# Padding of the routed-row regions: from whole regions ahead of the scatters to one sub-tile at each expert's end

A Trainium2 kernel in raw Bass, reviewed for correctness before it was run.

## The reference

~~~python
import numpy as np
import jax
import jax.numpy as jnp
def _softmax(x, axis=-1):
    return jax.nn.softmax(x, axis=axis)
def _gelu(x):
    return jax.nn.gelu(x, approximate=True)
def _silu(x):
    return jax.nn.silu(x)
def _sigmoid(x):
    return jax.nn.sigmoid(x)
def _layernorm(x, axis=-1, eps=1e-05):
    m = jnp.mean(x, axis=axis, keepdims=True)
    v = jnp.var(x, axis=axis, keepdims=True)
    return (x - m) / jnp.sqrt(v + eps)
def _scatter_add(tgt, idx, src, axis=0):
    return tgt.at[idx].add(src)
def _segment_sum(src, seg, n):
    return jax.ops.segment_sum(src, seg, n)
kernel_name = 'mk_lm_tower_d1_tok_ids512_r4_e95f8c'
def setup_inputs(seed: int=0):
    np.random.seed(seed)
    _w = jnp.asarray
    def _rec_inputs():
        import jax
        import jax.numpy as jnp
        _rk = jax.random.key(seed)
        x = jax.random.randint(jax.random.fold_in(_rk, 1), (32, 512), 0, 64, jnp.int32)
        return x
    x = _rec_inputs()
    def _L0_tok_setup():
        import jax, jax.numpy as jnp
        import numpy as np
        B, S, H = (8, 2048, 128)
        VOCAB = 25000
        NGRAM_NS = (3, 4, 5, 6, 7, 8)
        def _ngram_hash(bytes_seq, n, vocab):
            b, s = bytes_seq.shape
            L = s - n + 1
            ngrams = jnp.stack([bytes_seq[:, j:j + L] for j in range(n)], axis=-1)
            weights = jnp.power(jnp.float32(256.0), jnp.arange(n, dtype=jnp.float32))
            hash_values = jnp.sum(ngrams.astype(jnp.float32) * weights, axis=-1)
            return (hash_values % vocab).astype(jnp.int32)
        key = jax.random.key(seed)
        ks = jax.random.split(key, 6)
        bytes_input = jax.random.randint(ks[0], (B, S), 0, 64, dtype=jnp.int32)
        byte_emb = jax.random.normal(ks[1], (64, H), dtype=jnp.float32) * 0.02
        ngram_emb = jax.random.normal(ks[2], (6, VOCAB, H), dtype=jnp.float32) * 0.02
        ngram_gates = jnp.ones((6,), dtype=jnp.float32)
        lim = 1.0 / np.sqrt(2 * H)
        W_enc = jax.random.uniform(ks[3], (H, 2 * H), dtype=jnp.float32, minval=-lim, maxval=lim)
        b_enc = jax.random.uniform(ks[4], (H,), dtype=jnp.float32, minval=-lim, maxval=lim)
        return {'bytes_input': bytes_input, 'byte_emb': byte_emb, 'ngram_emb': ngram_emb, 'ngram_gates': ngram_gates, 'W_enc': W_enc, 'b_enc': b_enc}
    _L0_tok_all = _L0_tok_setup()
    _L0_tok_in = {k: v for k, v in _L0_tok_all.items() if k in ('byte_emb', 'ngram_emb', 'ngram_gates', 'W_enc', 'b_enc')}
    del _L0_tok_all
    def _L0_attn_setup():
        import jax, jax.numpy as jnp
        import numpy as np
        H, HEADS, LAYERS = (128, 4, 3)
        HD = H // HEADS
        FFN = 4 * H
        B, S = (4, 512)
        EPS = 1e-05
        SCALE_BASE = 512.0
        GAMMAS = (1.0 - np.exp(np.linspace(np.log(1.0 / 32.0), np.log(1.0 / 512.0), HEADS))).astype(np.float32)
        def _xpos(x, downscale):
            L, d = (x.shape[-2], x.shape[-1])
            half = d // 2
            s = (jnp.arange(half, dtype=jnp.float32) + 0.4 * d) / (1.4 * d)
            pos = jnp.arange(L, dtype=jnp.float32)
            scale = s[None, :] ** (pos[:, None] / SCALE_BASE)
            inv_freq = 1.0 / 10000.0 ** (jnp.arange(half, dtype=jnp.float32) / half)
            ang = pos[:, None] * inv_freq[None, :]
            if downscale:
                scale = 1.0 / scale
            sin_s = jnp.repeat(jnp.sin(ang) * scale, 2, axis=-1)
            cos_s = jnp.repeat(jnp.cos(ang) * scale, 2, axis=-1)
            x1, x2 = (x[..., 0::2], x[..., 1::2])
            rot = jnp.stack([-x2, x1], axis=-1).reshape(x.shape)
            return x * cos_s + rot * sin_s
        def _layernorm(x, w, b):
            m = x.mean(-1, keepdims=True)
            v = ((x - m) ** 2).mean(-1, keepdims=True)
            return (x - m) / jnp.sqrt(v + EPS) * w + b
        def _decay_mask(L):
            n = jnp.arange(L)
            nm = n[:, None] - n[None, :]
            g = jnp.asarray(GAMMAS)
            return jnp.where((nm >= 0)[None], g[:, None, None] ** jnp.maximum(nm, 0)[None], 0.0)
        def _msr(X, WQ, WK, WV, WG, WO, gnw, gnb, D):
            Q = _xpos(jnp.einsum('bsh,nhd->bnsd', X, WQ), False)
            K = _xpos(jnp.einsum('bsh,nhd->bnsd', X, WK), True)
            V = jnp.einsum('bsh,nhd->bnsd', X, WV)
            A = jnp.einsum('bnsd,bntd->bnst', Q, K) * D[None]
            Y = jnp.einsum('bnst,bntd->bnsd', A, V)
            Y = jnp.transpose(Y, (0, 2, 1, 3))
            m = Y.mean(-1, keepdims=True)
            v = ((Y - m) ** 2).mean(-1, keepdims=True)
            Yn = ((Y - m) / jnp.sqrt(v + EPS)).reshape(X.shape[0], X.shape[1], H) * gnw + gnb
            G = X @ WG
            return G * jax.nn.sigmoid(G) * Yn @ WO
        def _reference_tuple_inner(X, WQ, WK, WV, WG, WO, gn_w, gn_b, ln1_w, ln1_b, ln2_w, ln2_b, ffn_w1, ffn_b1, ffn_w2, ffn_b2):
            D = _decay_mask(X.shape[1])
            for l in range(LAYERS):
                Y = _msr(_layernorm(X, ln1_w[l], ln1_b[l]), WQ[l], WK[l], WV[l], WG[l], WO[l], gn_w[l], gn_b[l], D) + X
                Hn = _layernorm(Y, ln2_w[l], ln2_b[l])
                X = jax.nn.gelu(Hn @ ffn_w1[l] + ffn_b1[l], approximate=False) @ ffn_w2[l] + ffn_b2[l] + Y
            return (X, jnp.einsum('bsh,bth->bst', X, X))
        key = jax.random.key(seed)
        ks = jax.random.split(key, 10)
        rn = lambda k, shape, sc: jax.random.normal(k, shape, jnp.float32) * sc
        return {'X': rn(ks[0], (B, S, H), 1.0), 'WQ': rn(ks[1], (LAYERS, HEADS, H, HD), 1.0 / H), 'WK': rn(ks[2], (LAYERS, HEADS, H, HD), 1.0 / H), 'WV': rn(ks[3], (LAYERS, HEADS, H, HD), 1.0 / H), 'WG': rn(ks[4], (LAYERS, H, H), 1.0 / H), 'WO': rn(ks[5], (LAYERS, H, H), 1.0 / H), 'gn_w': jnp.ones((LAYERS, H), jnp.float32), 'gn_b': jnp.zeros((LAYERS, H), jnp.float32), 'ln1_w': jnp.ones((LAYERS, H), jnp.float32), 'ln1_b': jnp.zeros((LAYERS, H), jnp.float32), 'ln2_w': jnp.ones((LAYERS, H), jnp.float32), 'ln2_b': jnp.zeros((LAYERS, H), jnp.float32), 'ffn_w1': rn(ks[6], (LAYERS, H, FFN), (2.0 / (H + FFN)) ** 0.5), 'ffn_b1': jnp.zeros((LAYERS, FFN), jnp.float32), 'ffn_w2': rn(ks[7], (LAYERS, FFN, H), (2.0 / (H + FFN)) ** 0.5), 'ffn_b2': jnp.zeros((LAYERS, H), jnp.float32)}
    _L0_attn_all = _L0_attn_setup()
    _L0_attn_in = {k: v for k, v in _L0_attn_all.items() if k in ('WQ', 'WK', 'WV', 'WG', 'WO', 'gn_w', 'gn_b', 'ln1_w', 'ln1_b', 'ln2_w', 'ln2_b', 'ffn_w1', 'ffn_b1', 'ffn_w2', 'ffn_b2')}
    del _L0_attn_all
    def _L0_ffn_setup():
        import jax, jax.numpy as jnp
        import numpy as np
        B, N, D, E = (8, 2048, 128, 8)
        H = 2 * D
        key = jax.random.key(seed)
        ks = jax.random.split(key, 7)
        s = 0.02
        return {'x': jax.random.normal(ks[0], (B, N, D), dtype=jnp.float32), 'W1': jax.random.normal(ks[1], (E, D, H), dtype=jnp.float32) * s, 'b1': jnp.zeros((E, H), dtype=jnp.float32), 'W2': jax.random.normal(ks[2], (E, H, D), dtype=jnp.float32) * s, 'b2': jnp.zeros((E, D), dtype=jnp.float32), 'Wg': jax.random.normal(ks[3], (D, E), dtype=jnp.float32) * s, 'bg': jnp.zeros((E,), dtype=jnp.float32)}
    _L0_ffn_all = _L0_ffn_setup()
    _L0_ffn_in = {k: v for k, v in _L0_ffn_all.items() if k in ('W1', 'b1', 'W2', 'b2', 'Wg', 'bg')}
    del _L0_ffn_all
    return {'x': x, 'L0_tok_byte_emb': _L0_tok_in['byte_emb'], 'L0_tok_ngram_emb': _L0_tok_in['ngram_emb'], 'L0_tok_ngram_gates': _L0_tok_in['ngram_gates'], 'L0_tok_W_enc': _L0_tok_in['W_enc'], 'L0_tok_b_enc': _L0_tok_in['b_enc'], 'L0_attn_WQ': _L0_attn_in['WQ'], 'L0_attn_WK': _L0_attn_in['WK'], 'L0_attn_WV': _L0_attn_in['WV'], 'L0_attn_WG': _L0_attn_in['WG'], 'L0_attn_WO': _L0_attn_in['WO'], 'L0_attn_gn_w': _L0_attn_in['gn_w'], 'L0_attn_gn_b': _L0_attn_in['gn_b'], 'L0_attn_ln1_w': _L0_attn_in['ln1_w'], 'L0_attn_ln1_b': _L0_attn_in['ln1_b'], 'L0_attn_ln2_w': _L0_attn_in['ln2_w'], 'L0_attn_ln2_b': _L0_attn_in['ln2_b'], 'L0_attn_ffn_w1': _L0_attn_in['ffn_w1'], 'L0_attn_ffn_b1': _L0_attn_in['ffn_b1'], 'L0_attn_ffn_w2': _L0_attn_in['ffn_w2'], 'L0_attn_ffn_b2': _L0_attn_in['ffn_b2'], 'L0_ffn_W1': _L0_ffn_in['W1'], 'L0_ffn_b1': _L0_ffn_in['b1'], 'L0_ffn_W2': _L0_ffn_in['W2'], 'L0_ffn_b2': _L0_ffn_in['b2'], 'L0_ffn_Wg': _L0_ffn_in['Wg'], 'L0_ffn_bg': _L0_ffn_in['bg']}
def reference(x, L0_tok_byte_emb, L0_tok_ngram_emb, L0_tok_ngram_gates, L0_tok_W_enc, L0_tok_b_enc, L0_attn_WQ, L0_attn_WK, L0_attn_WV, L0_attn_WG, L0_attn_WO, L0_attn_gn_w, L0_attn_gn_b, L0_attn_ln1_w, L0_attn_ln1_b, L0_attn_ln2_w, L0_attn_ln2_b, L0_attn_ffn_w1, L0_attn_ffn_b1, L0_attn_ffn_w2, L0_attn_ffn_b2, L0_ffn_W1, L0_ffn_b1, L0_ffn_W2, L0_ffn_b2, L0_ffn_Wg, L0_ffn_bg):
    import jax
    import jax.numpy as jnp
    def _L0_tok_ref(bytes_input, byte_emb, ngram_emb, ngram_gates, W_enc, b_enc):
        import jax, jax.numpy as jnp
        import numpy as np
        B, S, H = (8, 2048, 128)
        VOCAB = 25000
        NGRAM_NS = (3, 4, 5, 6, 7, 8)
        def _ngram_hash(bytes_seq, n, vocab):
            b, s = bytes_seq.shape
            L = s - n + 1
            ngrams = jnp.stack([bytes_seq[:, j:j + L] for j in range(n)], axis=-1)
            weights = jnp.power(jnp.float32(256.0), jnp.arange(n, dtype=jnp.float32))
            hash_values = jnp.sum(ngrams.astype(jnp.float32) * weights, axis=-1)
            return (hash_values % vocab).astype(jnp.int32)
        b, s = bytes_input.shape
        byte_embeds = byte_emb[bytes_input]
        acc = jnp.zeros((b, s, H), dtype=byte_embeds.dtype)
        for i, n in enumerate(NGRAM_NS):
            idx = _ngram_hash(bytes_input, n, VOCAB)
            e = ngram_emb[i][idx]
            gate = jax.nn.sigmoid(ngram_gates[i])
            scaled = e / jnp.float32(n) * gate
            acc = acc.at[:, :s - n + 1].add(scaled)
        ngram_mean = acc / jnp.float32(len(NGRAM_NS))
        combined = jnp.concatenate([byte_embeds, ngram_mean], axis=-1)
        encoded = jnp.einsum('bsd,hd->bsh', combined, W_enc) + b_enc
        return encoded
    def _L0_attn_ref(X, WQ, WK, WV, WG, WO, gn_w, gn_b, ln1_w, ln1_b, ln2_w, ln2_b, ffn_w1, ffn_b1, ffn_w2, ffn_b2):
        import jax, jax.numpy as jnp
        import numpy as np
        H, HEADS, LAYERS = (128, 4, 3)
        HD = H // HEADS
        FFN = 4 * H
        B, S = (4, 512)
        EPS = 1e-05
        SCALE_BASE = 512.0
        GAMMAS = (1.0 - np.exp(np.linspace(np.log(1.0 / 32.0), np.log(1.0 / 512.0), HEADS))).astype(np.float32)
        def _xpos(x, downscale):
            L, d = (x.shape[-2], x.shape[-1])
            half = d // 2
            s = (jnp.arange(half, dtype=jnp.float32) + 0.4 * d) / (1.4 * d)
            pos = jnp.arange(L, dtype=jnp.float32)
            scale = s[None, :] ** (pos[:, None] / SCALE_BASE)
            inv_freq = 1.0 / 10000.0 ** (jnp.arange(half, dtype=jnp.float32) / half)
            ang = pos[:, None] * inv_freq[None, :]
            if downscale:
                scale = 1.0 / scale
            sin_s = jnp.repeat(jnp.sin(ang) * scale, 2, axis=-1)
            cos_s = jnp.repeat(jnp.cos(ang) * scale, 2, axis=-1)
            x1, x2 = (x[..., 0::2], x[..., 1::2])
            rot = jnp.stack([-x2, x1], axis=-1).reshape(x.shape)
            return x * cos_s + rot * sin_s
        def _layernorm(x, w, b):
            m = x.mean(-1, keepdims=True)
            v = ((x - m) ** 2).mean(-1, keepdims=True)
            return (x - m) / jnp.sqrt(v + EPS) * w + b
        def _decay_mask(L):
            n = jnp.arange(L)
            nm = n[:, None] - n[None, :]
            g = jnp.asarray(GAMMAS)
            return jnp.where((nm >= 0)[None], g[:, None, None] ** jnp.maximum(nm, 0)[None], 0.0)
        def _msr(X, WQ, WK, WV, WG, WO, gnw, gnb, D):
            Q = _xpos(jnp.einsum('bsh,nhd->bnsd', X, WQ), False)
            K = _xpos(jnp.einsum('bsh,nhd->bnsd', X, WK), True)
            V = jnp.einsum('bsh,nhd->bnsd', X, WV)
            A = jnp.einsum('bnsd,bntd->bnst', Q, K) * D[None]
            Y = jnp.einsum('bnst,bntd->bnsd', A, V)
            Y = jnp.transpose(Y, (0, 2, 1, 3))
            m = Y.mean(-1, keepdims=True)
            v = ((Y - m) ** 2).mean(-1, keepdims=True)
            Yn = ((Y - m) / jnp.sqrt(v + EPS)).reshape(X.shape[0], X.shape[1], H) * gnw + gnb
            G = X @ WG
            return G * jax.nn.sigmoid(G) * Yn @ WO
        def _reference_tuple_inner(X, WQ, WK, WV, WG, WO, gn_w, gn_b, ln1_w, ln1_b, ln2_w, ln2_b, ffn_w1, ffn_b1, ffn_w2, ffn_b2):
            D = _decay_mask(X.shape[1])
            for l in range(LAYERS):
                Y = _msr(_layernorm(X, ln1_w[l], ln1_b[l]), WQ[l], WK[l], WV[l], WG[l], WO[l], gn_w[l], gn_b[l], D) + X
                Hn = _layernorm(Y, ln2_w[l], ln2_b[l])
                X = jax.nn.gelu(Hn @ ffn_w1[l] + ffn_b1[l], approximate=False) @ ffn_w2[l] + ffn_b2[l] + Y
            return (X, jnp.einsum('bsh,bth->bst', X, X))
        return _reference_tuple_inner(X, WQ, WK, WV, WG, WO, gn_w, gn_b, ln1_w, ln1_b, ln2_w, ln2_b, ffn_w1, ffn_b1, ffn_w2, ffn_b2)[0]
    def _L0_ffn_ref(x, W1, b1, W2, b2, Wg, bg):
        import jax, jax.numpy as jnp
        import numpy as np
        B, N, D, E = (8, 2048, 128, 8)
        H = 2 * D
        Bs, Ns, Ds = x.shape
        xf = x.reshape(Bs * Ns, Ds)
        logits = xf @ Wg + bg
        idx = jnp.argmax(logits, axis=-1)
        out = jnp.zeros_like(xf)
        num_experts = W1.shape[0]
        for e in range(num_experts):
            h = jax.nn.relu(xf @ W1[e] + b1[e])
            y = h @ W2[e] + b2[e]
            out = jnp.where((idx == e)[:, None], y, out)
        return out.reshape(Bs, Ns, Ds)
    h = _L0_tok_ref(x, L0_tok_byte_emb, L0_tok_ngram_emb, L0_tok_ngram_gates, L0_tok_W_enc, L0_tok_b_enc)
    h = h + _L0_attn_ref(_layernorm(h, axis=-1), L0_attn_WQ, L0_attn_WK, L0_attn_WV, L0_attn_WG, L0_attn_WO, L0_attn_gn_w, L0_attn_gn_b, L0_attn_ln1_w, L0_attn_ln1_b, L0_attn_ln2_w, L0_attn_ln2_b, L0_attn_ffn_w1, L0_attn_ffn_b1, L0_attn_ffn_w2, L0_attn_ffn_b2)
    h = h + _L0_ffn_ref(_layernorm(h, axis=-1), L0_ffn_W1, L0_ffn_b1, L0_ffn_W2, L0_ffn_b2, L0_ffn_Wg, L0_ffn_bg)
    return h
_drawn_inputs = setup_inputs
def setup_inputs(seed=0):
    import zlib
    import numpy as np
    out = dict(_drawn_inputs(seed))
    spreads = {'L0_tok_ngram_gates': (1.0, 0.6),
     'L0_attn_gn_w': (1.0, 0.6),
     'L0_attn_gn_b': (0.0, 0.8),
     'L0_attn_ln1_w': (1.0, 0.6),
     'L0_attn_ln1_b': (0.0, 0.8),
     'L0_attn_ln2_w': (1.0, 0.2),
     'L0_attn_ln2_b': (0.0, 0.1),
     'L0_attn_ffn_b1': (0.0, 0.1),
     'L0_attn_ffn_b2': (0.0, 0.1),
     'L0_ffn_b1': (0.0, 0.493),
     'L0_ffn_b2': (0.0, 0.1),
     'L0_ffn_bg': (0.0, 0.1)}
    factors = {'L0_tok_ngram_emb': 3.587,
     'L0_attn_WQ': 6.827,
     'L0_attn_WK': 6.734,
     'L0_attn_WV': 6.729,
     'L0_attn_WG': 8.0,
     'L0_attn_WO': 7.866}
    for name, (base, spread) in spreads.items():
        noise = np.random.default_rng([zlib.crc32(name.encode()), seed]).standard_normal(out[name].shape)
        drawn = base * np.exp(spread * noise) if base else spread * noise
        out[name] = jnp.asarray(drawn.astype(out[name].dtype))
    for name, factor in factors.items():
        out[name] = (out[name] * factor).astype(out[name].dtype)
    return out
~~~

## The kernel before

This version passed the check below.

Parts that the change does not touch are left out, as marked.

~~~python
from contextlib import ExitStack
import numpy as np
import concourse.bass as bass
from concourse import mybir
F32 = mybir.dt.float32
BF16 = mybir.dt.bfloat16
I32 = mybir.dt.int32
U32 = mybir.dt.uint32
ALU = mybir.AluOpType
ACT = mybir.ActivationFunctionType
AX_X = mybir.AxisListType.X
P = 128
S = 512
CH = S // P
H = 128
HEADS = 4
HD = H // HEADS
LAYERS = 3
FFN = 512
FB = FFN // P
VOCAB = 64
GRAMS = (3, 4, 5, 6, 7, 8)
NG = len(GRAMS)
HASHES = 25000
E = 8
EH = 256
EB = EH // P
DONE = 1 << 20
LATER_GATHERS = (7.05, 12.5, 21.34, 22.17, 59.24, 65.47, 86.1, 94.55, 101.98, 104.91, 113.22, 119.36)
SETUP_AT = {
# ... lines 31 to 38 left out
FIRST_GATHERS = ((-15, -13.75, -12.5, -11.25, -10, -8.75, -7.5, -6.25, -5, -3.75, -2.5, -1.25), (-15, -13.75, -12.5, -11.25, -10, -8.75, -7.5, -6.25, -5, -3.75, -2.5, -1.25), (-15, -13.75, -12.5, -11.25, -10, -8.75, -7.5, -6.25, -5, -3.75, -2.5, -1.25), (-15, -13.75, -12.5, -11.25, -10, -8.75, -7.5, -6.25, -5, -3.75, -2.5, -1.25))
NEXT_GATHERS = ((30, 32.6, 35.2, 37.8, 40.4, 43, 45.6, 48.2, 50.8, 53.4, 56, 58.6), (30, 32.6, 35.2, 37.8, 40.4, 43, 45.6, 48.2, 50.8, 53.4, 56, 58.6), (30, 32.6, 35.2, 37.8, 40.4, 43, 45.6, 48.2, 50.8, 53.4, 56, 58.6), (30, 32.6, 35.2, 37.8, 40.4, 43, 45.6, 48.2, 50.8, 53.4, 56, 58.6))
LAGS = ((0.09, 11.97), (28.45, 40.29))
EARLY = ((-28.98, -2.51), (18.9, 32.82))
CLOSING = ((2.87, 3.04), (0.35, 0.57))
AT = {
# ... lines 45 to 104 left out
FIRST_AT = {
# ... lines 106 to 165 left out
TILE = 512
TC = TILE // P
SETS = 4
SUB = 256
SC = SUB // P
EPS = 1e-5
ROW = H + 4
NORMS = 2 * LAYERS
OWN = NORMS - 1
APART = 0.35
WIDE = H + 1
LT_COLS = 4 * H + WIDE + FFN + FB * WIDE
EXPERT_COLS = EH + EB * H + EB + H
# ... lines 179 to 184 left out
CONST, CONST_COLS = columns([
# ... lines 186 to 189 left out
PARAM, PARAM_COLS = columns([
# ... lines 191 to 193 left out
LW, _ = columns([("qk", 2 * H), ("v", H), ("g", H), ("o", WIDE), ("w1", FFN), ("w2", FB * WIDE)])
EW, _ = columns([("w1", EH), ("w2", EB * H), ("b1", EB), ("b2", H)])
def constants(n_tokens):
# ... lines 197 to 206 left out
    sign = np.tile([-1.0, 1.0], half)
# ... lines 208 to 230 left out
def tower_program(nc, x, gram_table, layer_w, params, consts, expert_w, out):
# ... lines 232 to 240 left out
    slots = nc.dram_tensor("routed_rows", (E * region + TILE, ROW), F32, kind="Internal").ap()
    with ExitStack() as ctx:
        def sb(name, shape, dt=F32):
            return ctx.enter_context(nc.sbuf_tensor(name, shape, dt))
        def sem(name):
            return ctx.enter_context(nc.semaphore(name))
# ... lines 247 to 267 left out
        def param(name, k=None, width=1):
            a = par[:, PARAM[name]]
            return a if k is None else a[:, k * width:(k + 1) * width]
        xi = sb("xi", [P, P + 8], I32)
        mult_i = sb("mult_i", [P, 4], I32)
        idx_all = sb("idx_all", [P, NG, rows], U32)
        grams = two(sb, "grams", [P, NG, CH, H])
        xb = two(sb, "xb", [P, S], I32)
        onehot = two(sb, "onehot", [P, S], BF16)
        h0 = [two(sb, f"h0_{s}", [P, CH, H]) for s in range(2)]
        X0 = two(sb, "X0", [P, CH, WIDE + 1])
        X = two(sb, "X", [P, CH, WIDE + 1])
# ... lines 280 to 292 left out
        V = two(sb, "V", [P, CH, H])
# ... lines 294 to 303 left out
        A = [hid[s][:, :, :, :].rearrange("p h (c x) (y q) -> p h c (x y) q", c=2, q=P) for s in range(2)]
# ... lines 305 to 310 left out
        rstd0 = two(sb, "rstd0", [P, CH])
        row = two(sb, "row", [P, CH, ROW])
        logit = two(sb, "logit", [P, CH, E])
        top = two(sb, "top", [P, CH])
# ... lines 315 to 318 left out
        slot = two(sb, "slot", [P, CH], U32)
        base = sb("base", [P, CH + 1, E])
        def lent(buf, at, shape, dt=F32):
            flat_buf = buf[:, :, :] if len(buf.shape) == 3 else buf[:, :, :, :].rearrange("p a c n -> p (a c) n")
            flat_buf = flat_buf.rearrange("p a n -> p (a n)")
            n = int(np.prod(shape))
            v = flat_buf[:, at:at + n]
            v = v if dt == F32 else v.bitcast(dt)
            return v if len(shape) == 1 else v.rearrange("p (a n) -> p a n", a=shape[0])
        GP = NG * P
        PAIR = 2 * CH
        REST = rows - PAIR
        win = sb("win", [P, 8, rows])
        xf = lent(hid[0], 0, [P + 8])
        def hash_buffers(cols, make):
            n = cols.stop - cols.start
            f = [make(k, [NG, n]) for k in range(5)]
            return dict(cols=cols, n=n, hv=f[0], quot=f[1], limb=f[2:4], quot_i=f[4].bitcast(I32),
                        mod_i=[f[2].bitcast(I32), f[3].bitcast(I32), f[0].bitcast(I32)], lane=make(5, [4, n]))
        pair_hash = lent(hid[0], P + 8, [5 * NG + 4, PAIR])
        rest_hash = [lent(hid[1], 0, [NG, REST]), lent(hid[1], NG * REST, [NG, REST]), sb("rest_limb", [P, NG, REST])]
        spare_hash = lent(qm[1], 0, [2 * NG + 4, REST])
        hashes = [
            hash_buffers(slice(0, PAIR), lambda k, shape: pair_hash[:, k * NG:k * NG + shape[0], :]),
            hash_buffers(slice(PAIR, rows), lambda k, shape: (rest_hash[k][:, :, :] if k < 3
                         else spare_hash[:, (k - 3) * NG:(k - 3) * NG + shape[0], :]))]
        sched = sb("sched", [1, 2, later], I32)
        cnt = sb("cnt", [1, 4, E])
        cnt_i = sb("cnt_i", [1, 2, E], I32)
        cum = sb("cum", [1, E])
        taken = sb("taken", [1, E + 1])
        first_past = sb("first_past", [1, 2 * SETS, E])
        first_sum = sb("first_sum", [1, 2, 2 * SETS])
        first_sched = sb("first_sched", [1, 2, 2 * SETS], I32)
        past = lent(qk[0], 0, [later, E])[0:1]
        pastn = lent(qk[1], 0, [later, E])[0:1]
        tiled = lent(qk[0], later * E, [3, later])[0:1]
        pad = sb("pad", [P, TC, ROW])
        er = [lent(grams[0], j * TC * ROW, [TC, ROW]) for j in range(SETS)]
        ew = [lent(grams[1], j * EXPERT_COLS, [EXPERT_COLS]) for j in range(4)] + \
             [lent(grams[0], SETS * TC * ROW, [EXPERT_COLS])] + \
             [lent(qm[0], j * EXPERT_COLS, [EXPERT_COLS]) for j in range(3)]
        e_id_in = sb("e_id_in", [P, SETS, TC], U32)
        e_id = sb("e_id", [P, SETS, TC], U32)
        exn, exT, ehb, ey = xn + V, xT + zp, sq + [h0[0][0], h0[1][0]], side_n + [h0[0][1], h0[1][1]]
        eh = [hid[j // 2][:, j % 2].rearrange("p (b x) n -> p b (x n)", b=EB) for j in range(SETS)]
        psum = ctx.enter_context(nc.psum_tensor("psum", [P, 8, 512], F32))
        def bank(s, k):
            return psum[:, 4 * s + k, :]
        def chunks(ap):
            return ap.rearrange("p (c n) -> p c n", c=CH)
        s_con, s_par, s_lw, s_x = sem("con_loaded"), sem("par_loaded"), sem("lw_loaded"), sem("x_loaded")
        s_v = sem("vector_steps_done")
        s_pool = sem("gpsimd_steps_done")
        s_p = sem("setup_gpsimd_steps")
        s_gate_t = sem("gate_tanh_ready")
        s_hash_i = sem("hash_sum_ready")
        s_hash_f = sem("setup_vector_steps")
        s_hash_T = sem("setup_tensor_steps")
        BYTES_CAST, PAIR_MOD, PAIR_QUOT, PAIR_IDX, FIRST_SETUP, REST_MOD, REST_QUOT, REST_IDX, SETUP_1, SETUP_2, FIRST_TILES, SCHEDULED = range(1, 13)
        waits_passed = sem("waits_passed")
        g_done = halves("grams_gathered")
        x_in = two(sem, "bytes_loaded")
        hot = two(sem, "onehot_ready")
        acc_step = halves("gram_sum_steps")
        accT_p = two(sem, "gram_sum_transposed")
        accT_s = two(sem, "gram_sum_copied")
        h0_p = two(sem, "h0_in_psum")
        h0_s = two(sem, "h0_ready")
        n_ss = halves("norm_square_sums_ready")
        x_s = two(sem, "layer_output_ready")
        x0_s = two(sem, "layer_input_ready")
        x0_mom = two(sem, "embedding_moments_ready")
        x0_scale = two(sem, "embedding_rstd_ready")
        x0_ss = two(sem, "layer_input_square_sums_ready")
# ... lines 394 to 417 left out
        o_p = two(sem, "o_in_psum")
        y1_s = two(sem, "attention_residual_ready")
        f_p = two(sem, "ffn_hidden_in_psum")
        f_s = two(sem, "ffn_hidden_ready")
        ff_p = two(sem, "ffn_out_in_psum")
        r_mom = two(sem, "router_moments_ready")
        r_scale = two(sem, "router_rstd_ready")
        r_n = two(sem, "router_norm_applied")
        rT_p = two(sem, "router_norm_transposed")
        rT_s = two(sem, "router_transpose_ready")
        r_lg = two(sem, "logits_in_psum")
        r_pk = two(sem, "choice_ready")
        r_pos = two(sem, "places_in_psum")
        r_slot = two(sem, "slots_ready")
        r_done = two(sem, "rows_scattered")
        e_pad = two(sem, "regions_padded")
        def each_set(name):
            return [sem(f"{name}{j}") for j in range(SETS)]
        e_in = each_set("rows_loaded")
        e_w = each_set("weights_loaded")
        e_xn = sem("tile_normed")
        e_T = sem("tile_transposed")
        e_xT = sem("tile_transpose_ready")
        e_hp = sem("expert_hidden_in_psum")
        e_hs = sem("expert_hidden_ready")
        e_yp = sem("expert_out_in_psum")
        e_hb = sem("tile_bias_added")
        e_ys = sem("expert_out_ready")
        e_out = each_set("expert_rows_stored")
        block = ctx.enter_context(nc.Block())
        def nth(it, per, k):
            return it * per + (k + 1)
# ... lines 450 to 452 left out
        ATTEND, FEED = 29.8, 14.4
        FIRST, EMBED, ROUTE = 20, 70.6, 62
# ... lines 455 to 465 left out
        def sequences(s, h, attend, feed):
            for it in range(pairs):
                for l in range(LAYERS):
                    yield attend(it, s, l, h), ATTEND
# ... lines 470 to 473 left out
        def beside(s, h, embed, route):
            yield early(embed(0, s, h)), FIRST + ROUTE + LAGS[s][h] - EARLY[s][h]
            for it in range(pairs):
                if it + 1 < pairs:
                    yield embed(it + 1, s, h), EMBED
                    yield route(it, s, h), ROUTE if it + 2 < pairs else ROUTE + EMBED
                else:
                    yield early(route(it, s, h), CLOSING[s][h]), 0
        def spaced(part, name):
            for n, _ in enumerate(part):
                yield SETUP_AT[name][n]
        def main_program(embed, attend, feed, route, *others, setup=None):
            streams = [(s, h, LAGS[s][h]) for s in range(2) for h in range(2)]
            by_progress(*[one_by_one(lag + FIRST, *sequences(s, h, attend, feed)) for s, h, lag in streams],
                        *[one_by_one(EARLY[s][h], *beside(s, h, embed, route)) for s, h, _ in streams],
                        *[one_by_one(EARLY[s][h], *other(s, h)) for s, h, _ in streams for other in others],
                        *([one_by_one(LAGS[0][0], (setup(), 0))] if setup else []))
        def at(name, it, s, h, l=0):
            if it == 0:
                return FIRST_AT[name][2 * s + h][l]
            return AT[name][2 * s + h][l]
        def pads_done(group):
            groups = range(group % 2, group + 1, 2)
            blocks = sum(4 if g == 0 else 2 - (2 * g + 3 > n_tokens // TILE) for g in groups)
            return 16 * (E * blocks + (group % 2 == 0))
        def half_chunks(h):
            return range(2 * h, 2 * h + 2)
        CS = [slice(2 * h, 2 * h + 2) for h in range(2)]
        TS = [slice(2 * h * P, (2 * h + 2) * P) for h in range(2)]
        def wide(ap):
            return ap[:, 0:2 * WIDE].rearrange("p (c n) -> p c n", n=WIDE)
        def bank_a(s, h):
            return bank(s, 2 * h)
        def bank_b(s, h):
            return bank(s, 2 * h + 1)
        @block.sync
        def _(sp):
            def padded(row):
                return slots[row:row + TILE, :].rearrange("(p c) w -> p c w", p=P)
            def pad_block(block, group):
                for e in range(E):
                    sp.dma_start(padded(e * region + block * TILE), pad[:, :, :]).then_inc(e_pad[group % 2], 16)
            sp.wait_ge(s_p, 1)
            sp.dma_start(xi[0:rows, 0:P], x[0:batches, :].rearrange("b (q t) -> (b q) t", t=P)).then_inc(s_x, 16)
            sp.dma_start(xi[0:rows - 1, P:P + 7],
                         x[0:batches, :].rearrange("b (q t) -> (b q) t", t=P)[1:rows, 0:7]).then_inc(s_x, 16)
            first, last = CONST["eye"].start, CONST["eye"].stop
            sp.dma_start(con[:, first:last], consts[:, first:last]).then_inc(s_x, 16)
            for part in (slice(0, first), slice(last, CONST_COLS)):
                sp.dma_start(con[:, part], consts[:, part]).then_inc(s_con, 16)
            sp.dma_start(par[:, :], params).then_inc(s_par, 16)
            sp.dma_start(lw[:, :, :], layer_w.rearrange("l p n -> p l n")).then_inc(s_lw, 16)
            for s in range(2):
                sp.dma_start(xb[s][:, :], x[s:s + 1, :].partition_broadcast(P)).then_inc(x_in[s], 16)
            sp.wait_ge(s_hash_f, FIRST_SETUP)
            for h in range(2):
                sp.wait_ge(acc_step[1][h], NG)
            for block in range(4):
                pad_block(block, 0)
            sp.dma_start(padded(E * region), pad[:, :, :]).then_inc(e_pad[0], 16)
            for it in range(1, pairs):
                if it > 1:
                    sp.wait_ge(e_pad[it % 2], pads_done(it - 2))
                for s in range(2):
                    if 2 * it + 2 + s <= n_tokens // TILE:
                        pad_block(2 * it + 2 + s, it)
                    sp.wait_ge(hot[s], nth(it - 1, 2, 1))
                    sp.dma_start(xb[s][:, :], x[it * 2 + s:it * 2 + s + 1, :].partition_broadcast(P))\
                      .then_inc(x_in[s], 16)
            for s in range(2):
                sp.wait_ge(x_in[s], 16 * pairs)
            def load_rows(off, j, t):
                sp.dma_start(er[j][:, SC * t:SC * (t + 1), :],
                             slots[off, :].rearrange("(c p) w -> p c w", p=P)).then_inc(e_in[j], 16)
            def load_weights(ex, j, t):
                sp.dma_start(ew[2 * j + t], expert_w[ex, :, :].rearrange("a p n -> (a p) n")).then_inc(e_w[j], 16)
            def first_tiles(j):
                for t in range(2):
                    off = sp.value_load(first_sched[0:1, 0, 2 * j + t:2 * j + t + 1], min_val=0, max_val=E * region)
                    load_rows(bass.ds(off, SUB), j, t)
                    ex = sp.value_load(first_sched[0:1, 1, 2 * j + t:2 * j + t + 1], min_val=0, max_val=E - 1)
                    load_weights(bass.ds(ex, 1), j, t)
            for h in range(2):
                for s in range(2):
                    sp.wait_ge(acc_step[s][h], pairs * NG)
            sp.wait_ge(s_hash_f, FIRST_TILES)
            for s in range(2):
                sp.wait_ge(r_done[s], 16 * CH * (pairs - 1))
            for j in range(2):
                first_tiles(j)
            sp.wait_ge(y_p[0], nth(pairs * LAYERS - 1, 2, 1))
            for j in range(2, SETS):
                first_tiles(j)
            for s in range(2):
                sp.wait_ge(r_done[s], 16 * CH * pairs)
            for group in (pairs - 2, pairs - 1):
                sp.wait_ge(e_pad[group % 2], pads_done(group))
            sp.wait_ge(s_hash_f, SCHEDULED)
            def next_rows(it, j):
                sp.wait_ge(e_hb, nth(it, SETS, j))
                for t in range(2):
                    off = sp.value_load(sched[0:1, 0, bass.ds(it * 2 * SETS + (2 * j + t), 1)],
                                        min_val=0, max_val=E * region)
                    load_rows(bass.ds(off, SUB), j, t)
            with sp.Fori(0, units // SETS) as it:
                for j in range(SETS):
                    next_rows(it, j)
            for j in range(SETS):
                sp.wait_ge(e_in[j], (units // SETS + 1) * 32)
                sp.wait_ge(e_w[j], (units // SETS + 1) * 32)
        @block.gpsimd
        def _(pool):
            pool.memset(xi[:, :], 0).then_inc(s_p, 1)
# ... lines 587 to 592 left out
            def mod_sum(b, ready):
# ... lines 594 to 600 left out
                yield
                pool.wait_ge(s_hash_f, ready)
                pool.tensor_tensor(mod_i[0], mod_i[0], times(0), ALU.mult)
                yield
# ... lines 605 to 609 left out
            def mod_rest(b, ready):
                def times(k):
                    return mult_i[:, k:k + 1].unsqueeze(2).to_broadcast([P, NG, b["n"]])
                yield
                pool.wait_ge(s_hash_f, ready)
                done[0] += 1
                pool.tensor_tensor(b["quot_i"], b["quot_i"], times(2), ALU.mult).then_inc(s_p, 1)
                yield
                pool.wait_ge(s_p, done[0])
                pool.tensor_tensor(b["mod_i"][0], b["mod_i"][0], b["quot_i"], ALU.add).then_inc(s_hash_i, 1)
            for part in (mod_sum(hashes[0], PAIR_MOD), mod_rest(hashes[0], PAIR_QUOT)):
                for _ in part:
                    pass
            pool.wait_ge(s_hash_f, PAIR_IDX)
            def setup():
                yield from spaced(mod_sum(hashes[1], REST_MOD), "pool sums")
                yield from spaced(mod_rest(hashes[1], REST_QUOT), "pool rest")
            step = [0]
            def link(ins):
# ... lines 629 to 631 left out
            def gathered(it, s, h):
                for n in range(2 * NG):
                    yield (FIRST_GATHERS[2 * s + h], NEXT_GATHERS[2 * s + h], LATER_GATHERS)[min(it, 2)][n]
                    if n == 0 and it == 1:
                        pool.wait_ge(s_hash_f, REST_IDX)
                    if n == 0 and it:
                        pool.wait_ge(acc_step[s][h], it * NG)
                    g, c = n // 2, 2 * h + n % 2
                    at = (it * 2 + s) * CH + c
                    pool.indirect_dma_start(grams[s][:, g, c, :], None, gram_table,
                                            bass.IndirectOffsetOnAxis(ap=idx_all[:, g, at:at + 1], axis=0))\
                        .then_inc(g_done[s][h], 16)
            def gathers(s, h):
                for it in range(pairs):
                    yield gathered(it, s, h), (FIRST + LAGS[s][h] - EARLY[s][h], 72, 3 * (ATTEND + FEED))[min(it, 2)]
            def norm_rstd(it, s, k, h):
# ... lines 648 to 660 left out
            def attend(it, s, l, h):
                if l:
                    yield at("pool rstd1", it, s, h, l)
                    norm_rstd(it, s, 2 * l - 1, h)
                yield at("pool gr", it, s, h, l)
                n = CH * HEADS // 2
                c = slice(h * n, (h + 1) * n)
                pool.wait_ge(y_ms[s], nth(it * LAYERS + l, 2, h))
                pool.tensor_tensor(gr[s][:, c], ms[s][:, c], const("half")[:, 0:n], ALU.pow).then_inc(y_r[s], 1)
            def feed(it, s, l, h):
                yield at("pool rstd2", it, s, h, l)
                norm_rstd(it, s, 2 * l, h)
            def route(it, s, h):
                yield at("pool rstd_r", it, s, h)
                pool.wait_ge(r_mom[s], nth(it, 2, h))
                rstd_in_place(row[s][:, CS[h], H + 2:H + 3]).then_inc(r_scale[s], 1)
                yield at("pool scatter", it, s, h)
                pool.wait_ge(r_slot[s], nth(it, 2, h))
                pool.wait_ge(e_pad[max(it - 1, 0) % 2], pads_done(max(it - 1, 0)))
                for c in half_chunks(h):
                    pool.indirect_dma_start(slots, bass.IndirectOffsetOnAxis(ap=slot[s][:, c:c + 1], axis=0),
                                            row[s][:, c, :], None).then_inc(r_done[s], 16)
            main_program(embed, attend, feed, route, gathers, setup=setup)
            for s in range(2):
                for h in range(2):
                    pool.wait_ge(g_done[s][h], pairs * (16 * NG * 2))
            def rows_out(it, last=False):
                for j in range(SETS):
                    wait_apart(pool, e_ys, nth(it, SETS, j + 2), waits_passed)
                    for c in range(SC if last and j == SETS - 1 and tiles < 2 * units else TC):
                        pool.indirect_dma_start(out, bass.IndirectOffsetOnAxis(ap=e_id[:, j, c:c + 1], axis=0),
                                                ey[j][:, c, :], None, bounds_check=n_tokens - 1, oob_is_err=False)\
                            .then_inc(e_out[j], 16)
            with pool.Fori(0, units // SETS - 1) as it:
                rows_out(it)
            rows_out(units // SETS - 1, last=True)
            for j in range(SETS):
                unused = TC - SC if j == SETS - 1 and tiles < 2 * units else 0
                pool.wait_ge(e_out[j], 16 * ((units // SETS) * TC - unused))
        @block.scalar
        def _(act):
            act.wait_ge(s_hash_T, 1)
            for part in (slice(0, PAIR), slice(PAIR, rows)):
                for n in range(2):
                    last = act.activation(win[:, 4 * n:4 * n + 4, part],
# ... lines 706 to 795 left out
            def next_weights(it, j):
                act.wait_ge(e_hb, nth(it, SETS, j))
                act.wait_ge(e_yp, nth(it, SETS, j))
                act.wait_ge(s_hash_f, SCHEDULED)
                for t in range(2):
                    ex = act.value_load(sched[0:1, 1, bass.ds(it * 2 * SETS + (2 * j + t), 1)],
# ... lines 802 to 820 left out
        def _(dve):
# ... lines 822 to 826 left out
            dve.wait_ge(s_x, 48)
            dve.tensor_copy(xf, xi[:, :]).then_inc(s_hash_f, 1)
            low = [k for k, n in enumerate(GRAMS) if n < 8]
            def hash_front(b):
# ... lines 831 to 860 left out
                for n in range(2):
# ... lines 862 to 864 left out
                    link(dve.scalar_tensor_tensor(mod_i[n], quot, -float(HASHES), limb[n], ALU.mult, ALU.add))
                dve.tensor_copy(mod_i[2], hv).then_inc(s_hash_f, 1)
            def hash_middle(b, sums):
                yield
                dve.wait_ge(s_hash_i, sums)
                link(dve.tensor_copy(b["quot"], b["mod_i"][0]))
                dve.tensor_scalar(b["quot_i"], b["quot"], 1.0 / HASHES, None, ALU.mult).then_inc(s_hash_f, 1)
            def hash_back(b, sums):
                hv, quot, n = b["hv"], b["quot"], b["n"]
# ... lines 874 to 885 left out
                link(dve.tensor_tensor(ends, ends, const("beyond").unsqueeze(2).to_broadcast([P, NG, n // CH]), ALU.max))
                dve.tensor_copy(idx_all[:, :, b["cols"]], hv).then_inc(s_hash_f, 1)
            def at_once(*parts):
                for part in parts:
# ... lines 890 to 980 left out
            def embed(it, s, h):
# ... lines 982 to 989 left out
                for g in range(NG):
# ... lines 991 to 994 left out
                    else:
                        dve.wait_ge(acc_step[s][h], nth(it, NG, g - 1))
                        last = dve.scalar_tensor_tensor(acc, grams[s][:, g, CS[h], :], gate[:, g:g + 1], acc,
                                                        ALU.mult, ALU.add)
                    last.then_inc(acc_step[s][h], 1)
                yield at("dve mom0", it, s, h)
                dve.wait_ge(h0_s[s], nth(it, 2, h))
# ... lines 1002 to 1074 left out
            def first_tiles():
# ... lines 1076 to 1090 left out
                dve.tensor_scalar(first_sched[0:1, 1, :], first_sum[0:1, 0, :], float(E - 1), None, ALU.min)
                link(dve.scalar_tensor_tensor(first_sum[0:1, 1, :], first_sum[0:1, 0, :], float(region),
                                              first_sum[0:1, 1, :], ALU.mult, ALU.add))
                dve.tensor_scalar(first_sched[0:1, 0, :], first_sum[0:1, 1, :], float(E * region), None, ALU.min)\
                   .then_inc(s_hash_f, 1)
            def route(it, s, h):
                cs = CS[h]
                moments = row[s][:, :, H + 1:H + 3]
                yield at("dve row", it, s, h)
                if it:
                    dve.wait_ge(r_done[s], it * (16 * CH))
                dve.wait_ge(x_s[s], nth(it * LAYERS + LAYERS - 1, 2, h))
                token = row[s][:, cs, H:H + 1].bitcast(I32)
                dve.tensor_scalar(token, token, float(2 * S), None, ALU.add)
                for c in half_chunks(h):
                    last = dve.scalar_tensor_tensor(row[s][:, c, 0:H], X[s][:, c, 1:WIDE], X[s][:, c, 0:1],
                                                    h0[s][it % 2][:, c, :], ALU.add, ALU.add)
                link(last)
                side_norm(s, h, row[s][:, :, 0:H], moments, r_mom[s])
                yield at("dve rn", it, s, h)
                dve.wait_ge(r_scale[s], nth(it, 2, h))
                side_norm_apply(s, h, row[s][:, :, 0:H], moments, side_n[s]).then_inc(r_n[s], 1)
                def each(a):
                    return a.unsqueeze(2).to_broadcast([P, 2, E])
                yield at("dve pick", it, s, h)
                dve.wait_ge(r_lg[s], nth(it, 2, h))
                link(dve.tensor_tensor(logit[s][:, cs, :],
                                          bank_b(s, h)[:, 0:2 * E].rearrange("p (c e) -> p c e", e=E),
                                          param("bg").unsqueeze(1).to_broadcast([P, 2, E]), ALU.add))
                link(dve.tensor_reduce(top[s][:, cs], logit[s][:, cs, :], axis=AX_X, op=ALU.max))
                for c in half_chunks(h):
                    last = dve.scalar_tensor_tensor(picked[s][:, c, :], logit[s][:, c, :], top[s][:, c:c + 1],
                                                    const("rank"), ALU.is_ge, ALU.mult)
                link(last)
                link(dve.tensor_reduce(top[s][:, cs], picked[s][:, cs, :], axis=AX_X, op=ALU.max))
                dve.tensor_tensor(pick_bf[s][:, cs, :], picked[s][:, cs, :], each(top[s][:, cs]), ALU.is_equal)\
                   .then_inc(r_pk[s], 1)
# ... lines 1128 to 1130 left out
                for c in half_chunks(h):
                    i = c % 2
                    link(dve.tensor_tensor(base[:, c + 1, :], places[:, (2 + i) * E:(3 + i) * E], base[:, c, :], ALU.add))
                link(dve.tensor_tensor(place[s][:, cs, :], places[:, 0:2 * E].rearrange("p (c e) -> p c e", e=E),
                                          base[:, cs, :], ALU.add))
                if h == 1:
                    dve.tensor_copy(base[:, 0, :], base[:, CH, :])
                link(dve.tensor_tensor(place[s][:, cs, :], place[s][:, cs, :], pick_bf[s][:, cs, :], ALU.mult))
                link(dve.tensor_reduce(slot_f[s][:, cs], place[s][:, cs, :], axis=AX_X, op=ALU.add))
                link(dve.tensor_scalar(slot[s][:, cs], slot_f[s][:, cs], 0.0, None, ALU.add))
                dve.tensor_copy(slot_f[s][:, cs], slot[s][:, cs]).then_inc(r_slot[s], 1)
                if it == pairs - 2 and s == 1 and h == 1:
                    first_tiles()
            main_program(embed, attend, feed, route, setup=setup)
            def schedule():
                full_tiles(1, SUB - 1)
                link(dve.tensor_tensor(cnt[0:1, 2, :], cnt[0:1, 1, :], taken[0:1, 0:E], ALU.subtract))
                running_sum(cnt[0:1, 2, :])
# ... lines 1149 to 1156 left out
                link(dve.tensor_scalar(tiled[0:1, 2, :], tiled[0:1, 2, :], taken[0:1, 0:1], None, ALU.add))
                link(dve.tensor_scalar(tiled[0:1, 2, :], tiled[0:1, 2, :], float(SUB), None, ALU.mult))
                link(dve.scalar_tensor_tensor(tiled[0:1, 2, :], tiled[0:1, 0, :], float(region), tiled[0:1, 2, :],
                                              ALU.mult, ALU.add))
                link(dve.tensor_scalar(sched[0:1, 0, :], tiled[0:1, 2, :], float(E * region), None, ALU.min))
                dve.tensor_scalar(sched[0:1, 1, :], tiled[0:1, 0, :], float(E - 1), None, ALU.min).then_inc(s_hash_f, 1)
            def normed(it, j):
                dve.wait_ge(e_in[j], (it + 1) * 32)
                for c in range(TC):
                    last = dve.tensor_scalar(exn[j][:, c, :], er[j][:, c, 0:H], er[j][:, c, H + 1:H + 2],
                                             er[j][:, c, H + 2:H + 3], ALU.subtract, ALU.mult)
                last.then_inc(e_xn, 1)
            def biased(it, j, first=False):
# ... lines 1170 to 1172 left out
                for t in range(2):
                    c = slice(SC * t, SC * (t + 1))
                    dve.tensor_tensor(ehb[j][:, c, :], er[j][:, c, 0:H],
                                      ew[2 * j + t][:, EW["b2"]].unsqueeze(1).to_broadcast([P, SC, H]), ALU.add)
                dve.tensor_copy(e_id_in[:, j, :].unsqueeze(2), er[j][:, :, H:H + 1].bitcast(U32)).then_inc(e_hb, 1)
            def result(it, j, first=False):
                dve.wait_ge(e_yp, nth(it, SETS, j))
                dve.wait_ge(e_hb, nth(it, SETS, j))
                if not first:
                    wait_apart(dve, e_out[j], it * (16 * TC), waits_passed)
                dve.tensor_copy(e_id[:, j, :], e_id_in[:, j, :])
                dve.tensor_tensor(ey[j][:, :, :], chunks(bank(j % 2, 3)), ehb[j][:, :, :], ALU.add).then_inc(e_ys, 1)
            def tiles_of(it, first=False):
                for j in range(SETS):
                    if j == 0:
                        normed(it, SETS - 1)
                    else:
                        normed(it + 1, j - 1)
                    result(it, j, first)
                    if j < 2:
                        biased(it, j + 2, first)
                    else:
                        biased(it + 1, j - 2)
            dve.sem_inc(e_ys, 2)
            for j in range(SETS - 1):
                normed(0, j)
            for j in range(2):
                biased(0, j, first=True)
            schedule()
            tiles_of(0, first=True)
            with dve.Fori(1, units // SETS) as it:
                tiles_of(it)
        @block.tensor
        def _(pe):
            def mm(dst, lhsT, rhs, start=True, stop=True):
                return pe.matmul(dst, lhsT, rhs, start=start, stop=stop)
            pe.wait_ge(s_hash_f, BYTES_CAST)
            for w in range(8):
                last = pe.transpose(bank(1, 2 + w // 4)[:, (w % 4) * P:(w % 4) * P + P], xf[:, w:w + P], eye)
# ... lines 1212 to 1216 left out
            pe.wait_ge(s_con, 32)
            pe.wait_ge(s_hash_f, FIRST_SETUP)
            def transposes(dst, src, cs):
                for c in cs:
# ... lines 1221 to 1229 left out
            def chunk(c):
                return slice(c * P, (c + 1) * P)
            def embed(it, s, h):
                yield at("pe accT", it, s, h)
                pe.wait_ge(acc_step[s][h], (it + 1) * NG)
                if it:
                    pe.wait_ge(f_s[s], nth((it - 1) * LAYERS + 1, 4, 2 * h + 1))
# ... lines 1237 to 1248 left out
            def attend(it, s, l, h):
# ... lines 1250 to 1254 left out
                if it == 0 and l:
                    pe.wait_ge(s_hash_f, (FIRST_SETUP, SETUP_1, SETUP_2)[l])
                pe.wait_ge(xT_s[s][h], nth(it, NORMS, 2 * l))
                if l == 1 and it:
                    pe.wait_ge(r_pk[s], nth(it - 1, 2, h))
                if l == 2 and it + 1 < pairs:
                    pe.wait_ge(accT_s[s], nth(it + 1, 2, h))
                for c in half_chunks(h):
# ... lines 1263 to 1281 left out
                for i in range(2):
                    for r in range(2):
                        part = slice(64 * r, 64 * r + 64)
                        last = mm((a, b)[r][:, i * 2 * P:(i + 1) * 2 * P].rearrange("p (j q) -> p j q", j=2),
                                  qkT[s][part, h, 1, i, :], qm[s][part, h, 0:2, chunk(i)])
# ... lines 1287 to 1294 left out
                for c in half_chunks(h):
                    i = c % 2
                    for n in range(HEADS):
                        d = slice(n * HD, (n + 1) * HD)
                        last = mm(a[d, chunk(i)], V[s][:, c, d], A[s][:, h, n // 2, 2 * i + n % 2, :], False, i == 1)
                last.then_inc(y_p[s], 1)
# ... lines 1301 to 1364 left out
            def turn(it, j):
                pe.wait_ge(e_xn, nth(it, SETS, j))
                transposes(bank(j % 2, 0), exn[j], range(TC)).then_inc(e_T, 1)
            def up(it, j):
                pe.wait_ge(e_xT, nth(it, SETS, j))
# ... lines 1370 to 1427 left out
def kernel(**inputs):
# ... lines 1429 to 1433 left out
    args = [nc.dram_tensor(k, v.shape, mybir.dt.from_np(v.dtype), kind="ExternalInput").ap()
            for k, v in arrays.items()]
    out = nc.dram_tensor("out", (batches * S, H), F32, kind="ExternalOutput").ap()
# ... lines 1437 to 1440 left out
~~~

## The change

The expert phase reads `slots` in sub-tiles of `SUB` rows, so rows past an expert's last token must hold harmless pad rows. Instead of filling every expert's whole region beforehand and holding each scatter until its blocks are padded, this version waits until the final counts are known. It then writes one `SUB`-row pad block where each expert's rows end; the one at `E * region` for unused tiles is still written early, after `FIRST_SETUP`. The end rows come from the running `base` on the vector engine, cast to `pad_from`. The sync engine loads them into registers as DMA offsets, which removes most of the pad traffic and the scatters' wait.

~~~diff
--- before.py
+++ after.py
@@ -352,9 +352,10 @@
         first_sched = sb("first_sched", [1, 2, 2 * SETS], I32)
         past = lent(qk[0], 0, [later, E])[0:1]
         pastn = lent(qk[1], 0, [later, E])[0:1]
         tiled = lent(qk[0], later * E, [3, later])[0:1]
-        pad = sb("pad", [P, TC, ROW])
+        pad = sb("pad", [P, SC, ROW])
+        pad_from = sb("pad_from", [1, E], I32)
         er = [lent(grams[0], j * TC * ROW, [TC, ROW]) for j in range(SETS)]
         ew = [lent(grams[1], j * EXPERT_COLS, [EXPERT_COLS]) for j in range(4)] + \
              [lent(grams[0], SETS * TC * ROW, [EXPERT_COLS])] + \
              [lent(qm[0], j * EXPERT_COLS, [EXPERT_COLS]) for j in range(3)]
@@ -374,9 +375,9 @@
         s_gate_t = sem("gate_tanh_ready")
         s_hash_i = sem("hash_sum_ready")
         s_hash_f = sem("setup_vector_steps")
         s_hash_T = sem("setup_tensor_steps")
-        BYTES_CAST, PAIR_MOD, PAIR_QUOT, PAIR_IDX, FIRST_SETUP, REST_MOD, REST_QUOT, REST_IDX, SETUP_1, SETUP_2, FIRST_TILES, SCHEDULED = range(1, 13)
+        BYTES_CAST, PAIR_MOD, PAIR_QUOT, PAIR_IDX, FIRST_SETUP, REST_MOD, REST_QUOT, REST_IDX, SETUP_1, SETUP_2, FIRST_TILES, ENDS, SCHEDULED = range(1, 14)
         waits_passed = sem("waits_passed")
         g_done = halves("grams_gathered")
         x_in = two(sem, "bytes_loaded")
         hot = two(sem, "onehot_ready")
@@ -429,9 +430,9 @@
         r_pk = two(sem, "choice_ready")
         r_pos = two(sem, "places_in_psum")
         r_slot = two(sem, "slots_ready")
         r_done = two(sem, "rows_scattered")
-        e_pad = two(sem, "regions_padded")
+        e_pad = sem("tile_ends_padded")
         def each_set(name):
             return [sem(f"{name}{j}") for j in range(SETS)]
         e_in = each_set("rows_loaded")
         e_w = each_set("weights_loaded")
@@ -491,12 +492,8 @@
         def at(name, it, s, h, l=0):
             if it == 0:
                 return FIRST_AT[name][2 * s + h][l]
             return AT[name][2 * s + h][l]
-        def pads_done(group):
-            groups = range(group % 2, group + 1, 2)
-            blocks = sum(4 if g == 0 else 2 - (2 * g + 3 > n_tokens // TILE) for g in groups)
-            return 16 * (E * blocks + (group % 2 == 0))
         def half_chunks(h):
             return range(2 * h, 2 * h + 2)
         CS = [slice(2 * h, 2 * h + 2) for h in range(2)]
         TS = [slice(2 * h * P, (2 * h + 2) * P) for h in range(2)]
@@ -507,13 +504,10 @@
         def bank_b(s, h):
             return bank(s, 2 * h + 1)
         @block.sync
         def _(sp):
-            def padded(row):
-                return slots[row:row + TILE, :].rearrange("(p c) w -> p c w", p=P)
-            def pad_block(block, group):
-                for e in range(E):
-                    sp.dma_start(padded(e * region + block * TILE), pad[:, :, :]).then_inc(e_pad[group % 2], 16)
+            def pad_rows(at):
+                sp.dma_start(slots[at, :].rearrange("(p c) w -> p c w", p=P), pad[:, :, :]).then_inc(e_pad, 16)
             sp.wait_ge(s_p, 1)
             sp.dma_start(xi[0:rows, 0:P], x[0:batches, :].rearrange("b (q t) -> (b q) t", t=P)).then_inc(s_x, 16)
             sp.dma_start(xi[0:rows - 1, P:P + 7],
                          x[0:batches, :].rearrange("b (q t) -> (b q) t", t=P)[1:rows, 0:7]).then_inc(s_x, 16)
@@ -525,19 +519,11 @@
             sp.dma_start(lw[:, :, :], layer_w.rearrange("l p n -> p l n")).then_inc(s_lw, 16)
             for s in range(2):
                 sp.dma_start(xb[s][:, :], x[s:s + 1, :].partition_broadcast(P)).then_inc(x_in[s], 16)
             sp.wait_ge(s_hash_f, FIRST_SETUP)
-            for h in range(2):
-                sp.wait_ge(acc_step[1][h], NG)
-            for block in range(4):
-                pad_block(block, 0)
-            sp.dma_start(padded(E * region), pad[:, :, :]).then_inc(e_pad[0], 16)
+            pad_rows(slice(E * region, E * region + SUB))
             for it in range(1, pairs):
-                if it > 1:
-                    sp.wait_ge(e_pad[it % 2], pads_done(it - 2))
                 for s in range(2):
-                    if 2 * it + 2 + s <= n_tokens // TILE:
-                        pad_block(2 * it + 2 + s, it)
                     sp.wait_ge(hot[s], nth(it - 1, 2, 1))
                     sp.dma_start(xb[s][:, :], x[it * 2 + s:it * 2 + s + 1, :].partition_broadcast(P))\
                       .then_inc(x_in[s], 16)
             for s in range(2):
@@ -563,12 +549,15 @@
                 first_tiles(j)
             sp.wait_ge(y_p[0], nth(pairs * LAYERS - 1, 2, 1))
             for j in range(2, SETS):
                 first_tiles(j)
+            sp.wait_ge(s_hash_f, ENDS)
+            for e in range(E):
+                end = sp.value_load(pad_from[0:1, e:e + 1], min_val=0, max_val=E * region)
+                pad_rows(bass.ds(end, SUB))
             for s in range(2):
                 sp.wait_ge(r_done[s], 16 * CH * pairs)
-            for group in (pairs - 2, pairs - 1):
-                sp.wait_ge(e_pad[group % 2], pads_done(group))
+            sp.wait_ge(e_pad, 16 * (E + 1))
             sp.wait_ge(s_hash_f, SCHEDULED)
             def next_rows(it, j):
                 sp.wait_ge(e_hb, nth(it, SETS, j))
                 for t in range(2):
@@ -675,9 +664,8 @@
                 pool.wait_ge(r_mom[s], nth(it, 2, h))
                 rstd_in_place(row[s][:, CS[h], H + 2:H + 3]).then_inc(r_scale[s], 1)
                 yield at("pool scatter", it, s, h)
                 pool.wait_ge(r_slot[s], nth(it, 2, h))
-                pool.wait_ge(e_pad[max(it - 1, 0) % 2], pads_done(max(it - 1, 0)))
                 for c in half_chunks(h):
                     pool.indirect_dma_start(slots, bass.IndirectOffsetOnAxis(ap=slot[s][:, c:c + 1], axis=0),
                                             row[s][:, c, :], None).then_inc(r_done[s], 16)
             main_program(embed, attend, feed, route, gathers, setup=setup)
@@ -1192,8 +1180,9 @@
                     if j < 2:
                         biased(it, j + 2, first)
                     else:
                         biased(it + 1, j - 2)
+            dve.tensor_scalar(pad_from[0:1, :], base[0:1, 0, :], 0.0, None, ALU.add).then_inc(s_hash_f, 1)
             dve.sem_inc(e_ys, 2)
             for j in range(SETS - 1):
                 normed(0, j)
             for j in range(2):
~~~

## The check

The check is the build for the chip, then a run in the instruction-level simulator with its race detector on. The run must end, and the outputs must be finite and agree with the reference within bounds. The ways it can end:

A. it passes
B. a data race: two accesses to the same memory (SBUF, PSUM or DRAM) that nothing orders, a PSUM bank conflict among them
C. a semaphore race: a wait that different increments can meet, or an increment or clear that is not ordered with a wait and can change what the wait sees
D. deadlock or hang: instructions wait on each other for ever, whether the build finds the cycle, the simulator stops, or the run times out
E. NaN or inf turns up in an output or on the way
F. wrong values: finite, but they differ from the reference by more than the check allows
G. a read of memory that was never written or still holds another tile's data, or an access out of bounds
H. the build refuses the kernel: no space, an operand or instruction that the hardware rules do not allow, or a check of the builder such as low-precision accumulation
I. the chip stops the program with an error

## The review, before the run

**Coverage of `slots`.** No expert's region is padded ahead now, so every row that is read must have been scattered or padded. `load_rows` reads exactly `SUB` = 256 rows. An expert's last partial tile starts at or before its end and stops at most 255 rows past it. `pad_rows(bass.ds(end, SUB))` covers end to end+255. Unused tiles are clamped to `E * region`, which `pad_rows(slice(E * region, E * region + SUB))` fills.

The old block count was 4 + 14·2 + 1 = 33 blocks of 512, so a region appears to hold `n_tokens` + 512 rows. The largest end plus 256 stays inside it. For offset `E * region`, the tensor has `TILE` spare rows.

**Pad against scatter.** The last pair's scatters may still be in flight when the pads go out, since `r_done` at `16 * CH * pairs` is waited only afterwards. Scattered rows lie below the final `base` if `places` counts earlier tokens exclusively. Those lines are not shown. An inclusive count with a base of −1 would make the pad overwrite the last row. The name and the running-sum form suggest exclusive.

**Pad against early reads.** `first_tiles` loads come before the end pads. They take tiles already full after `pairs - 1` pairs, under `r_done` ≥ `16 * CH * (pairs - 1)`, so all their rows lie below the end. The old version already let these reads overlap the last scatters. A detector treating register or indirect addresses as the whole tensor would have stopped it.

**Least trusted: the `E * region` block before `first_tiles`.** Its completion used to be implied by the scatter's pad wait. Now `e_pad` is first waited after those loads. The hazard needs fewer than 2·`SETS` = 8 full tiles. There are 15·1024 = 15360 tokens, and eight experts lose less than one tile each, so at least 53 are full. The clamp is not reached.

**Pad source.** `pad` initialisation is not shown. The sync engine still waits `FIRST_SETUP`. The removed `acc_step[1][h]` wait came later in the same vector program, so the separate `FIRST_SETUP` wait looks like the data dependency and `acc_step` like pacing. If the memset came after `FIRST_SETUP`, this would be a race.

**`base` to `pad_from`.** `base[:, 0, :]` is written by `dve.tensor_copy(base[:, 0, :], base[:, CH, :])`, followed by several `link`ed instructions on the in-order engine before `main_program` ends. The read is therefore ordered. Values are at most `E * region`, about 135 thousand, exact in fp32. `pad_from` is its own buffer, written once. Its `then_inc` makes step 12, and the sync engine waits `ENDS` = 12 before `value_load`.

**Counts on `s_hash_f`.** `FIRST_TILES` is 11, the new instruction 12, and `schedule()` 13. The new line precedes `schedule()`, and all these increments come from the vector engine. The other waits use names.

**Counts on `e_pad`.** 1 + 8 DMAs of 16 give 144. The only wait is `16 * (E + 1)` = 144, a full total, so a partial mix cannot satisfy it. `next_rows` is issued by the same engine after it.

**Hang.** `ENDS` needs the vector engine to finish `main_program`, which needs nothing issued after that wait. All four `first_tiles` are issued earlier, so `normed(0, j)` can proceed.

**Other removed waits.** `xb` reuse is still held by `hot[s]`; `er` and `ew` reuse by `acc_step` at `pairs * NG` and by `y_p[0]`; `row` reuse by `r_done` on the vector engine. None leaned on `e_pad`.

**Build.** Shapes match: 256 rows as `(p c)` give [128, 2, ROW], equal to `pad`. SBUF use shrinks. Eight more `value_load`s on sync could press on registers, and a dynamic DRAM destination is new here, though the slicing form matches `load_rows`.

A 79%, B 6%, C 2%, D 2%, E 1%, F 3%, G 2%, H 4%, I 1%.
Forecast: A.

## The result

The version passed the check. It also gave the right result on a Trainium2 chip.

## Why

**Rows read are rows written.** `load_rows` fetches `SUB` = 256 rows at a time. A tail tile starts at or before its expert's end, so it reaches at most 255 rows past it. `pad_rows(bass.ds(end, SUB))` writes those rows from the end itself. Tiles clamped to `float(E * region)` read the block written by `pad_rows(slice(E * region, E * region + SUB))`. Rows further out are no longer written, and no load reaches them. A tail reached by loads of 512 rows could have met memory that was never written.

**The end is the right row.** A slot is `places` plus `base`, so `base` carries absolute rows of `slots`. After the last chunk, `dve.tensor_copy(base[:, 0, :], base[:, CH, :])` leaves the final values in entry 0, and `pad_from` takes them from partition 0. The pads land directly behind the scattered rows only if `base` counts the tokens already placed. The lines that form `places` are left out, but an end one row early could have put a pad row over each expert's last token. The matching outputs speak against that. The values stay at or below `E * region`, about 135 thousand, and survive the fp32 arithmetic into int32 exactly.

**Pads and scatters need no mutual wait.** The removed `pool.wait_ge(e_pad[max(it - 1, 0) % 2], pads_done(max(it - 1, 0)))` was needed because the old pads covered rows that scatters later filled. The new end pads lie above every scattered slot of their expert. They may therefore go out before the wait on `r_done[s]` at `16 * CH * pairs`. Issued from an intermediate `base`, they could have overwritten later tokens. `sp.wait_ge(s_hash_f, ENDS)` prevents this, since the increment stands after `main_program` on the vector engine.

**Early loads stay below the ends.** The loads of `first_tiles` precede the end pads. After 15 pairs, 15360 tokens are placed. Eight experts lose less than one tile each, so at least 53 of 60 tiles are full, more than the eight that are fetched. The rows of a full tile lie under the expert's end, so the later pads do not touch them. The clamped block is not needed there, although no wait on `e_pad` stands before those loads.

**Counts.** `FIRST_TILES` is 11, `ENDS` 12 and `SCHEDULED` 13. The vector engine makes step 12 just before `schedule()` makes step 13. With the range left at twelve names and the increment added, the wait for `SCHEDULED` could have passed before `sched` was written. On `e_pad`, one block plus eight ends give 9 · 16 = 144. The only wait is `sp.wait_ge(e_pad, 16 * (E + 1))`, the full total, and it stands before `next_rows`, the only later reader of `slots`.

**Source and progress.** The early pad still waits on `FIRST_SETUP`, and the run reported no race on `pad` without the two `acc_step` waits. The wait for `ENDS` stands after all four calls of `first_tiles`. The vector engine's main program does not depend on anything issued after it, so there is no cycle.

**Not settled.** No run with one of the slips named above is shown, so each of them is reasoned and not run. The fill of `pad`, the body of `link`, the lines of `first_tiles` that choose the early tiles and the definition of `region` are left out. How finely the race detector compares register-addressed DMAs with indirect ones is also not shown.

## On a chip

The chip run also gave the right result, so what stays open is timing and data: the end pads and the last scatters may be in flight together and are kept apart only by their row numbers, which follow from the routing of the inputs drawn. The Trainium skill's page "DMA: Bandwidth & Descriptors" says that nothing orders DMAs across the engines short of a wait for the full completion count; that the rows are disjoint rests on the code, and other routings were not run.

## The review in hindsight

The forecast was right. The deciding step was to replace the missing orders by row ranges: "`pad_rows(bass.ds(end, SUB))` covers end to end+255" closed the unwritten reads, and "Scattered rows lie below the final `base`" closed the unordered writes. The exclusive count was marked there as an assumption, and the matching outputs bear it out.

The count of at least 53 full tiles also mattered. It closed the place named as least trusted, where the block at `E * region` has no wait on `e_pad` before the early loads.

One step was right but briefly argued: "The read is therefore ordered" for `base` into `pad_from`. It leaned on `link` and on the in-order engine. The Trainium skill's page "VectorE: DVE Perf Modes" reports stale reads between consecutive vector instructions without a semaphore, and that a semaphore or one intervening vector instruction removed them. So between consecutive instructions order of issue alone would not do. The `link`ed ones among the four vector instructions of `route` that follow the copy plausibly supply the wait, though the body of `link` is left out.

## What to carry to other kernels

When blanket initialisation is replaced by filling only the tail, work out for the largest read how far it goes past the last valid row, and check that the fill covers at least that and touches no row that another writer fills. Where a wait between two writers is dropped and nothing else orders them, show that their rows are disjoint at every moment, and that the boundary is read only after its final update. When a step is inserted into a numbered semaphore sequence, recount the names against the order of the increments, and where several DMAs in flight together share a semaphore, make a wait on it ask for the full total of those DMAs.
